# A change to a kernel

A Trainium2 kernel in Tile. Each change is traced through the code before it is run; then its result is given, and at the end why.

## The inputs

From the reference program:

~~~python
kernel_name = 'mk_xattn_seq_d4_seqx_r4_0c78a6'
~~~

The reference program's inputs, by name, type and shape:

~~~text
x: float32 [8, 256, 512]
ctx_2048: float32 [8, 256, 512]
mask_BxS2_bf1: bool [8, 256]
mask_Bx1xSxS2_ff0: float32 [8, 1, 256, 256]
L0_xattn_ln1_w: float32 [512]
L0_xattn_ln1_b: float32 [512]
L0_xattn_q_w: float32 [512, 512]
L0_xattn_q_b: float32 [512]
L0_xattn_k_w: float32 [512, 512]
L0_xattn_k_b: float32 [512]
L0_xattn_v_w: float32 [512, 512]
L0_xattn_v_b: float32 [512]
L0_xattn_cproj_w: float32 [512, 512]
L0_xattn_cproj_b: float32 [512]
L0_xattn_ln2_w: float32 [512]
L0_xattn_ln2_b: float32 [512]
L0_xattn_fc_w: float32 [512, 2048]
L0_xattn_fc_b: float32 [2048]
L0_xattn_proj_w: float32 [2048, 512]
L0_xattn_proj_b: float32 [512]
L1_xattn_w_q: float32 [512, 512]
L1_xattn_w_k: float32 [512, 512]
L1_xattn_w_v: float32 [512, 512]
L1_xattn_w_o: float32 [512, 512]
L1_xattn_alpha: float32 []
L2_xattn_Wq: float32 [512, 512]
L2_xattn_bq: float32 [512]
L2_xattn_Wk: float32 [512, 128]
L2_xattn_bk: float32 [128]
L2_xattn_Wv: float32 [512, 128]
L2_xattn_bv: float32 [128]
L2_xattn_Wo: float32 [512, 512]
L2_xattn_bo: float32 [512]
L2_xattn_gamma: float32 [512]
L2_xattn_beta: float32 [512]
L3_xattn_Wq: float32 [512, 512]
L3_xattn_Wk: float32 [512, 512]
L3_xattn_Wv: float32 [512, 512]
L3_xattn_Wo: float32 [512, 512]
L3_xattn_ln_gamma: float32 [512]
L3_xattn_ln_beta: float32 [512]
L3_xattn_gate: float32 [1]
~~~

## The kernel

This version passes the check below. Parts that the changes do not touch are left out, as marked.

~~~python
from contextlib import ExitStack
import concourse.bass as bass
import concourse.tile as tile
from concourse import mybir
from concourse.masks import make_identity
from concourse._compat import with_exitstack
F = mybir.dt.float32
R = mybir.dt.float32r
U8 = mybir.dt.uint8
AF = mybir.ActivationFunctionType
ALU = mybir.AluOpType
AX = mybir.AxisListType
PSUM = bass.MemoryType.PSUM
STAGE = 4
P = 128
D = 512
PASSES = ((0, 0), (0, 1), (1, 0))
MMUS = 1.0 / 2400.0
B0, B0E = 6.2, 9.0
B2, B3 = 9.0, 5.5
LEAD = 5
N3, NFA = 0, 5
PRIO = 100
BURST = 4000
EL2 = 18.0
GA, GC = 0.044715, 0.7978845608028654
COLS = [
# ... lines 28 to 30 left out
COFF = {}
# ... lines 32 to 35 left out
NCOL = _o
ROWS = ["cproj_b", "proj_b", "bo2", "g2", "b2", "bv2r"]
WORDS = dict(a=2048, b=1024, c=512, v=1536)
def S(s):
    o = []
    for p in s.split(","):
        k, r = p[0], p[1:].split("-")
        o += [f"{k}{i}" for i in range(int(r[0]), int(r[-1]) + 1)]
    return o
SMALL = dict(sm1=8, st6=4, negm=3, mhl3=3, mhl=2, mx=2, mT=3)
C0_SB = dict(wk="a0-1", wv="a6-7", wq="a8-9", xs="a2-5", x8="a10-11", stg="b0-2", nat="b3-6", vo="b7-8,v0",
             h="b9-10", xt="c0-3", bc="c4-5", m="c6-8")
A0_SB = dict(stack="a12-15", wc="a0-1", w8="a2-5", x8="a10-11", at="a6-7", stg="b3,b4,b6",
             P="b5,b0-2", V="v1,v0", vo="b7", nat="b8,b9", h="b10", hc="c0-3", xt="c4-7", bc="c8")
FA_SB = dict(fw="a8-9", pw="a2-3", gs="a4-5", ys="a10-11", stg="b3,b4,b6", hl="c0-3", hr="b7-8", xt="c0-3", x32="c4-7", bc="b9")
FF_SB = dict(fw="a12-13,a8-9", pw="a14-15,a2-3", gs="a0-1,a4-5", ys="a10-11", stg="b3,b4,v1,b1", hl="b10,b5",
             hr="b6,v0,b7,b8", xt="c0-1,c4-7", bc="c8")
L_SB = dict(wq="a12-13", wo="a0-1", ws="a8-9,a2", x8="a4", cx="a5,a3", ec="a6", pk="a7", at="a10-11", stack="a14-15",
            ks="b0,b1", P="b2,b6,b7", nat="b3,b4", h="b5,b10,b9,b8", nd="c0-1", V4="c4", xt="c2", p1="c8",
            bc="c5-7", V="c3", va="v0", vb="v1")
L3_SB = dict(L_SB, wk="a8-9", wv="a2,a6", x8="a4-5", st5="a3", vo="b3,b4", V="v0-1",
             xt="c2", x32="c8")
ALLP = list(range(8))
PH_PS = dict(pp=[0, 1, 2], sm=[3, 4], st=[5, 6], av=[7])
@with_exitstack
def tile_xattn_stack(
# ... lines 62 to 84 left out
    w2v: bass.AP,
    w2o: bass.AP,
    w3qT: bass.AP,
    w3kT: bass.AP,
# ... lines 89 to 91 left out
):
    nc = tc.nc
    NTOK = x.shape[0]
    NB = NTOK // 256
    NG = NB // 2
    ctx.enter_context(nc.allow_non_contiguous_dma(reason="small strided loads"))
    const = ctx.enter_context(tc.tile_pool(name="const", bufs=1))
    pool = ctx.enter_context(tc.tile_pool(name="slots", bufs=1, reuse_waits="tile"))
    banks = ctx.enter_context(tc.tile_pool(name="banks", bufs=1, space=PSUM, reuse_waits="tile"))
    uid = [0]
    used = {}
    def nm(s):
        uid[0] += 1
        return f"{s}_{uid[0]}"
    class Phase:
        def __init__(self, sb, ps):
            self.sb = {k: S(v) for k, v in sb.items()}
            self.ps = ps
        def _next(self, ring):
            k = tuple(ring)
            used[k] = used.get(k, -1) + 1
            return ring[used[k] % len(ring)]
        def T(self, shape, dt, tag):
            shape = list(shape)
            if tag in SMALL:
                return pool.tile(shape, dt, tag=tag, bufs=SMALL[tag], name=nm(tag))
            s = self._next(self.sb[tag])
            words = WORDS[s[0]]
            t = pool.tile([P, words], dt, tag=s, bufs=1, name=nm(tag))
            n = 1
            for d in shape[1:]:
                n *= d
            assert n <= words, (tag, s, shape)
            t = t[: shape[0], :n]
            if len(shape) > 2:
                names = [f"d{i}" for i in range(1, len(shape))]
                t = t.rearrange(
                    f"p ({' '.join(names)}) -> p {' '.join(names)}", **{k: d for k, d in zip(names[1:], shape[2:])}
                )
            return t
        def T8(self, tag="x8"):
            t = self.T([P, 2, 2, 2, 256], R, tag)
            return [t[:, 0], t[:, 1]]
        def PS(self, tag):
            b = self._next(self.ps[tag])
            return banks.tile([P, D], F, tag=f"bank{b}", bufs=1, name=nm(tag))
    def dram(shape, name):
        return tc.dram_tile(shape, F, name=nm(name))
    def fp(ap):
        return ap.bitcast(F)
    ident = const.tile([P, P], F, name="ident")
    make_identity(nc, ident)
    mhalf = const.tile([P, 4], F, name="mhalf")
    nc.gpsimd.memset(mhalf, -0.5)
    def split(stg, w, scale=None, lo=None):
        lo = lo or nc.gpsimd
        if scale is None:
            nc.scalar.copy(w[:, 0], stg)
            lo.tensor_tensor(w[:, 1], stg, fp(w[:, 0]), ALU.subtract)
        else:
            nc.scalar.activation(w[:, 0], stg, AF.Copy, scale=scale)
            nc.vector.scalar_tensor_tensor(w[:, 1], stg, scale, fp(w[:, 0]), ALU.mult, ALU.subtract)
    def load_w(ph, src, tag, scale=None, lo=None, stag="stg"):
        ws = []
        v = src.rearrange("(i k p) n -> i p k n", k=2, p=P)
        n = src.shape[1]
        for i in range(v.shape[0]):
            stg = ph.T([P, 2, n], F, stag)
            nc.sync.dma_start(out=stg, in_=v[i])
            w = ph.T([P, 2, 2, n], R, tag)
            split(stg, w, scale, lo)
            ws.append(w)
        return ws
    def load_hl(ph, drs, tag):
        ws = []
        for d in drs:
            w = ph.T([P, 2, 2, D], R, tag)
            nc.sync.dma_start(out=fp(w), in_=d)
            ws.append(w)
        return ws
    def sel(ws, j, kc):
        return ws[kc // 2][:, j, kc % 2, :]
    def feat_steps(pt, ws, ft, xs, n):
        k = 0
        for kc in range(4):
            for wj, xj in PASSES:
                nc.tensor.matmul(
                    pt[:, :n],
                    lhsT=sel(ws, wj, kc)[:, ft * P : (ft + 1) * P],
                    rhs=sel(xs, xj, kc),
                    start=(k == 0),
                    stop=(k == 11),
                )
                k += 1
                yield
    def tok_steps(pt, xs, tt, ws, n):
        k = 0
        for kc in range(4):
            for xj, wj in PASSES:
                nc.tensor.matmul(
                    pt[:, :n],
                    lhsT=sel(xs, xj, kc)[:, tt * P : (tt + 1) * P],
                    rhs=sel(ws, wj, kc),
                    start=(k == 0),
                    stop=(k == 11),
                )
                k += 1
                yield
    def feat_mm(pt, ws, ft, xs, n=D):
        run(feat_steps(pt, ws, ft, xs, n))
        return 12 * n * MMUS
    def tok_mm(pt, xs, tt, ws, n=D):
        run(tok_steps(pt, xs, tt, ws, n))
        return 12 * n * MMUS
    def feat_g(pt, ws, ft, xs, n=D):
        yield from halves(feat_steps(pt, ws, ft, xs, n), 6 * n * MMUS)
    def tok_g(pt, xs, tt, ws, n=D):
        yield from halves(tok_steps(pt, xs, tt, ws, n), 6 * n * MMUS)
    def halves(gen, us):
        for k, _ in enumerate(gen):
            if k == 5:
                yield Open(us)
    def run(gen):
        while True:
            try:
                next(gen)
            except StopIteration as e:
                return e.value
    def mix(ga, gb, wa=1.0, wb=1.0):
        t = [0.0, 0.0]
        g = [ga, gb]
        w = [wa, wb]
        live = [True, True]
        while any(live):
# ... lines 226 to 236 left out
        def __init__(self):
            self.q = []
            self.now = 0.0
            self.acc = 0.0
            self.step = 0
            self.even = False
            self.open = None
            self.ran = []
        def add(self, gen, hot=False):
            e = [gen, 0.0]
            if hot:
                self.q.insert(sum(1 for x in self.q if x[2]), e + [True])
            else:
                self.q.append(e + [False])
            return gen
        def tick(self, us, budget):
            self.now += us
            self.acc = min(self.acc + budget, 8.0)
            self.ran = []
            while self.acc > 0.0 and self.one():
                pass
        def one(self):
            if self.open:
                self.adv(self.open)
                return True
            for again in (False, True):
                for e in self.q:
                    if e[1] <= self.now and (not self.even or again and self.acc > 1.4 or e not in self.ran):
                        self.ran.append(e)
                        self.adv(e)
                        return True
            return False
        def adv(self, e):
            try:
                c = next(e[0])
            except StopIteration:
                self.q.remove(e)
                return
            self.open = e if isinstance(c, Open) else None
            if c < 0.0:
                e[1] = self.now - c
            else:
                self.now += c
                self.acc -= c
        def until(self, cond):
            n = 0
            while not cond():
                self.adv(self.open or self.q[n % len(self.q)])
                n += 1
                assert n < 9000
            if self.even:
                self.acc = 0.0
        def drain(self):
            while self.q:
                self.ran = []
                if not self.one():
                    self.now = min(e[1] for e in self.q)
    fill = Fillers()
    def layer_norm_tiles(ph, tiles, eps):
# ... lines 296 to 301 left out
        rs = ph.T([P, n], F, "sm1")
        nc.gpsimd.tensor_scalar(rs, mv[:, :, 1], eps, None, ALU.add)
        nc.gpsimd.tensor_tensor(rs, rs, mhalf[:, 0:n], ALU.pow)
        for i, t in enumerate(tiles):
            nc.vector.tensor_scalar(t, t, mv[:, i, 0:1], rs[:, i : i + 1], ALU.subtract, ALU.mult)
        return tiles
    def to_feat(*a, **k):
        return run(to_feat_g(*a, **k))
    def to_feat_g(ph, tiles, w=None, b=None, tag="x8"):
        n = len(tiles)
        N = n * P
        m = 4 // n
        xs = ph.T8(tag) if n == 2 else [ph.T([P, 2, 2, N], R, tag) for _ in range(2)]
        for k0 in range(0, 4, m):
# ... lines 316 to 327 left out
            else:
# ... lines 329 to 331 left out
                nc.scalar.copy(hi, x32)
                nc.gpsimd.tensor_tensor(lo, x32, fp(hi), ALU.subtract)
            if k0 + m < 4:
                yield TR
        return xs
    def feat_out(ph, b, xs, wq, qd, biases):
        g, bb = divmod(b, 2)
        for f2 in range(2):
# ... lines 340 to 344 left out
            c += feat_mm(pt[:, 256:512], wq, 2 * f2 + 1, xs, n=256)
            nat = ph.T([P, 2, 2, 256], R, "nat")
            p3 = pt.rearrange("p (i t) -> p i t", i=2)
            if biases is None:
                nc.scalar.copy(nat[:, :, 0, :], p3)
                nc.vector.tensor_tensor(nat[:, :, 1, :], p3, fp(nat[:, :, 0, :]), ALU.subtract)
            else:
                for i in range(2):
                    hi, lo = nat[:, i, 0, :], nat[:, i, 1, :]
                    bias = biases[:, 2 * f2 + i : 2 * f2 + i + 1]
                    nc.scalar.activation(hi, p3[:, i], AF.Identity, bias=bias)
                    nc.vector.scalar_tensor_tensor(lo, p3[:, i], bias, fp(hi), ALU.add, ALU.subtract)
            if qd is q2d:
                d6 = q2d[b][f2].rearrange("i (s r) h t -> s (r h) i t", s=3)
                for s, j in enumerate((0, 1, 0)):
                    nc.sync.dma_start(out=d6[s], in_=fp(nat[:, :, j]))
            else:
                for i in range(2):
                    nc.sync.dma_start(out=qd[g][2 * f2 + i][bb].rearrange("j p t -> p j t"), in_=fp(nat[:, i]))
            yield c
    class Pair(list):
        def free(self):
            free_h.append(self.slot)
    def load_pair(ph, src, tag="h"):
        if ph.sb[tag][0][0] == "b":
            t = ph.T([P, 2, D], F, tag)
            nc.sync.dma_start(out=t, in_=src)
            return [t[:, 0], t[:, 1]]
        ts = []
        for i in range(2):
            t = ph.T([P, D], F, tag)
            nc.sync.dma_start(out=t, in_=src[:, i])
            ts.append(t)
        return ts
    class Lazy:
        def __init__(self, ph):
            self.ph, self.t = ph, None
        def __getitem__(self, i):
            if self.t is None:
                self.t = self.ph.T8("at")
            return self.t[i]
    free_h = []
    def take_pair(ph, src):
        s = free_h.pop(0)
        t = pool.tile([P, WORDS[s[0]]], F, tag=s, bufs=1, name=nm("h"))[:, : 2 * D].rearrange("p (i d) -> p i d", i=2)
        nc.sync.dma_start(out=t, in_=src)
        r = Pair([t[:, 0], t[:, 1]])
        r.slot = s
        return r
    def nat_d(name):
        return [[dram([2, 2, P, 256], name) for _ in range(4)] for _ in range(NG)]
    xp = x.rearrange("(b i p) d -> b p i d", i=2, p=P)
    cp_ = ctxn.rearrange("(b i p) d -> b p i d", i=2, p=P)
    outp = out.rearrange("(b i p) d -> b p i d", i=2, p=P)
    hd = [dram([P, 2, D], "hd") for _ in range(NB)]
    h1d = [dram([P, 2, D], "h1d") for _ in range(NB)]
    h2d = [dram([P, 2, D], "h2d") for _ in range(NB)]
    k0d, q0d, k3d, q3d = (nat_d(n) for n in ("k0d", "q0d", "k3d", "q3d"))
    v0d = [dram([P, 2, 768], "v0d") for _ in range(NB)]
    v3d = [dram([P, 2, 768], "v3d") for _ in range(NB)]
    q2d = [[dram([2, 96, 4, 256], "q2d") for _ in range(2)] for _ in range(NB)]
    k2d = [dram([96, 4, 2, 256], "k2d") for _ in range(4)]
    avd = [[dram([P, D], "avd") for _ in range(4)] for _ in range(NB)]
    med = [dram([P, 2, 2, D], "med") for _ in range(2)]
    wkvd = dram([P, 2, 2, D], "wkvd")
    mnd = [dram([P, 2, 2, D], "mnd") for _ in range(2)]
    ph1 = Phase(C0_SB, dict(pp=ALLP))
    def load_ctx(ph, g):
        xs = []
        v = ctxT[:, g * D : (g + 1) * D].rearrange("(i k p) n -> i p k n", k=2, p=P)
        for i in range(2):
            stg = ph.T([P, 2, D], F, "stg")
            nc.sync.dma_start(out=stg, in_=v[i])
            t = ph.T([P, 2, 2, D], R, "xs")
            split(stg, t, None, nc.vector)
            xs.append(t)
        return xs
# ... lines 422 to 425 left out
    for i in range(2):
        for src, o, tag in ((wkv, sws, "nat"), (ctv, sxs, "stg")):
            o.append(ph1.T([P, 2, D], F, tag))
            nc.sync.dma_start(out=o[i], in_=src[i])
# ... lines 430 to 435 left out
    colst = const.tile([P, NCOL], F, name="colst")
    nc.sync.dma_start(out=colst, in_=cols_in)
    scal = const.tile([P, 2], F, name="scal")
# ... lines 439 to 445 left out
    anyv = const.tile([NB, 1], F, name="anyv")
    nc.vector.tensor_reduce(anyv, mrow, AX.X, ALU.max)
    anyv_d = dram([NB, 1], "anyv_d")
    nc.sync.dma_start(out=anyv_d, in_=anyv)
    anyb = const.tile([P, NB], F, name="anyb")
    nc.sync.dma_start(out=anyb, in_=anyv_d.rearrange("b o -> o b").to_broadcast([P, NB]))
    mrow_d = dram([NB, 256], "mrow_d")
    nc.sync.dma_start(out=mrow_d, in_=mrow)
    mb0_d = dram([NB, 256], "mb0_d")
    nc.sync.dma_start(out=mb0_d, in_=fp(mb0))
    def cols(name):
        o, n = COFF[name]
        return colst[:, o : o + n]
    def col(name, i):
        return cols(name)[:, i : i + 1]
    def bcrow(ph, name):
        t = ph.T([P, D], F, "bc")
        i = ROWS.index(name)
        nc.sync.dma_start(out=t, in_=rows_in[i : i + 1, :].to_broadcast([P, D]))
        return t
    SC32 = 1.0 / 32.0**0.5
    qbs = const.tile([P, 4], F, name="qbs")
    nc.vector.tensor_scalar(qbs, cols("qb0"), SC32, None, ALU.mult)
    def values(ph, xs, tts, wv, vd):
        for kt in range(2):
            pt = ph.PS("pp")
            c = tok_mm(pt, xs, tts + kt, wv)
            V = ph.T([P, 8, 3, 32], F, "vo")
            nc.gpsimd.memset(V[:, :, 1, :], 1.0)
            nc.scalar.copy(V[:, :, 0:3:2, :], pt.rearrange("p (v x d) -> p v x d", x=2, d=32))
            nc.sync.dma_start(out=vd[:, kt], in_=V.rearrange("p v x d -> p (v x d)"))
            yield c
    TR = 8 * 2 * P * MMUS
    class Features:
        def __init__(self, ph, src, w, bias, tag):
            self.__dict__.update(ph=ph, w=w, bias=bias)
            self.hs = load_pair(ph, src, tag)
        def make(self):
            layer_norm_tiles(self.ph, self.hs, 1e-5)
            return to_feat(self.ph, self.hs, self.w, self.bias)
    def kv0(g, xs):
# ... lines 487 to 490 left out
        for ft in range(4):
# ... lines 492 to 494 left out
            nc.vector.scalar_tensor_tensor(k32, pt, col("kb0", ft), mbc, ALU.add, ALU.mult)
            nat = ph1.T([P, 2, 2, 256], R, "nat")
            k3 = k32.rearrange("p (b t) -> p b t", b=2)
            nc.scalar.copy(nat[:, :, 0, :], k3)
            nc.gpsimd.tensor_tensor(nat[:, :, 1, :], k3, fp(nat[:, :, 0, :]), ALU.subtract)
            nc.sync.dma_start(
                out=k0d[g][ft].rearrange("b j p t -> p (b j) t"), in_=fp(nat.rearrange("p b j t -> p (b j) t"))
            )
            yield c
        for bb in range(2):
            yield from values(ph1, xs, 2 * bb, wv, v0d[2 * g + bb])
    wv = load_w(ph1, wv0, "wv")
    wv_lo = [i for i in nc.cur_bb.bb.instructions if i.engine == mybir.EngineType.Pool][-1]
    run(kv0(0, xs0))
    wq = load_w(ph1, wq0, "wq", scale=SC32)
    fs = [Features(ph1, xp[b], "l1w", "l1b", "h") for b in range(2)]
    xs1 = load_ctx(ph1, 1)
# ... lines 512 to 517 left out
        def __init__(self, ts):
            self.ts = ts
            self.i = -1
        def next(self):
            self.i += 1
            return self.ts[self.i % len(self.ts)]
    def flat(t):
        return fp(t).rearrange("p h t -> p (h t)")
    class Burst:
        def __enter__(self):
            self.prev = None
            return self
        def __call__(self, o, lhsT, rhs, start, stop):
            def mm():
                self.prev = nc.tensor.matmul(
                    o, lhsT=lhsT, rhs=rhs, start=start, stop=stop, skip_group_check=True
                ).ins
            if self.prev is None:
                mm()
            else:
                with tc.issue_after(self.prev), tc.high_priority(BURST):
                    mm()
        def __exit__(self, *a):
            return False
    class Mha:
        NCH = 4
        US = 0.6
        ELAG = 2.0
        def __init__(self, ph, st, b, ft, qd, kd, vbias):
            self.__dict__.update(ph=ph, st=st, b=b, ft=ft, vbias=vbias)
            g, bb = divmod(b, 2)
            self.qv = qd[g][ft][bb].rearrange("j (d h) t -> (j d) (h t)", h=4)
            self.kv = kd[g][ft][bb].rearrange("j (d h) t -> (j d) (h t)", h=4)
        def load(self):
            b = self.b
            self.qs, self.ks = self.st.next(), self.st.next()
            qf, kf = flat(self.qs), flat(self.ks)
            nc.sync.dma_start(out=kf[0:32], in_=self.kv[0:32])
            nc.sync.dma_start(out=kf[32:96], in_=self.kv)
            nc.sync.dma_start(out=qf[0:64], in_=self.qv)
            nc.sync.dma_start(out=qf[64:96], in_=self.qv[0:32])
            nc.sync.dma_start(
                out=fp(self.ks)[96:97], in_=mb0_d[b : b + 1, :].unsqueeze(1).to_broadcast([1, 4, 256])
            )
        def A(self, h):
# ... lines 563 to 577 left out
            if h == 3:
                m = self.mhl = ph.T([P, 2, 8], R, "mhl3")
                nc.gpsimd.tensor_copy(m[:, 0], self.negm)
                nc.gpsimd.tensor_tensor(m[:, 1], self.negm, fp(m[:, 0]), ALU.subtract)
        def B(self):
            ph = self.ph
            mp = ph.PS("pp")
            nc.tensor.transpose(mp[0:16, 0:P], fp(self.mhl.rearrange("p j c -> p (j c)")), ident)
            mT = ph.T([32, P], R, "mT")[0:16]
            nc.scalar.copy(mT, mp[0:16, 0:P])
            nc.sync.dma_start(out=flat(self.qs)[97:99], in_=fp(mT))
# ... lines 589 to 610 left out
        def AV(self, kt):
            av, ft = self.av, self.ft
            with Burst() as mm:
                for h in (2, 3, 0, 1):
                    v = 192 * ft + 96 * (h // 2) + 64 * (h % 2)
                    mm(av[32 * h : 32 * h + 32, 0:256], self.V[:, kt, v : v + 32], self.ps[kt][:, h], kt == 0, False)
                for h in (2, 3, 0, 1):
                    v = 192 * ft + 32
                    mm(av[32 * h : 32 * h + 32, 256:512], self.V[:, kt, v : v + 32], self.ps[kt][:, h], False, kt == 1)
        def D(self):
# ... lines 621 to 631 left out
            if self.vbias is None:
                nc.scalar.copy(hi, o)
                nc.gpsimd.tensor_tensor(lo, o, fp(hi), ALU.subtract)
            else:
                bias = col(self.vbias, ft)
                nc.scalar.activation(hi, o, AF.Identity, bias=bias)
                nc.vector.scalar_tensor_tensor(lo, o, bias, fp(hi), ALU.add, ALU.subtract)
        def E(self):
            pass
    def pipeline(units, before, after, budget, ordered=lambda t: False):
# ... lines 642 to 644 left out
        def keep_order(first):
            for x in nc.cur_bb.bb.instructions[first:]:
                if x.engine == mybir.EngineType.PE:
                    if prev[0] is not None:
                        tc.add_manual_dep(
                            x,
                            prev[0].name,
                            mybir.DependencyInfo(mybir.DependencyClass.NoSync, mybir.DependencyReason.DATA),
                            reason="keep_order",
                        )
                    prev[0] = x
        def finish(e):
            units[e].D()
            late.append((fill.now + units[e].ELAG, e))
# ... lines 659 to 703 left out
    tg = const.tile([P, 1], F, name="tg")
    nc.scalar.activation(tg, scal[:, 1:2], AF.Tanh)
    tc.keep_in_program_order(nc.scalar.preload_act_table_set("natural_log_exp_and_others"))
    def stacks(ph, tag, n):
        o = []
        for _ in range(n):
            t = ph.T([P, 2, 4, 256], R, tag)
            o += [t[:, 0], t[:, 1]]
        return o
    st0 = stacks(ph2, "stack", 4)
    with tc.issue_after(wv_lo):
        for t in st0:
            nc.gpsimd.memset(fp(t[96:P]), 1.0)
    def proj(ph, b, at, wo, tiles, out_tile):
        for tt in range(2):
            pt = ph.PS("pp")
            c = tok_mm(pt, at, tt, wo)
            out_tile(b, tt, pt, tiles[tt])
            yield c
    def a0_in(b):
        ts = load_pair(ph2, xp[b])
        for t in ts:
            nc.gpsimd.tensor_tensor(t, t, cb, ALU.add)
        return ts
    def a0_out(b, tt, pt, t):
        nc.vector.tensor_tensor(t, pt, t, ALU.add)
        nc.sync.dma_start(out=hd[b][:, tt], in_=t)
        done0[0] += tt
    def fold(ph, wa, wb, dr):
        for jc in range(4):
            pt = ph.PS("pp")
            c = feat_mm(pt, wa, jc, wb)
            nat = ph.T([P, 2, D], R, "nat")
            nc.scalar.copy(nat[:, 0], pt)
            nc.vector.tensor_tensor(nat[:, 1], pt, fp(nat[:, 0]), ALU.subtract)
            nc.sync.dma_start(out=dr[jc // 2][:, :, jc % 2, :], in_=fp(nat))
            yield c
    done0, kv0n, tanh_table = [0], [False], [False]
    q0n = [2]
    l3w = {}
    def l0_x(b):
        return Features(ph2, xp[b], "l1w", "l1b", "hc")
    def l3_x(b):
        return Features(ph2, cp_[b], "lng", "lnb", "hc")
    def done_by(g):
        while done0[0] < 2 * g + 2:
            yield -1.0
    def a0_fill():
# ... lines 752 to 757 left out
        for i, (f, b) in enumerate(jobs):
            if N3 and f is l0_x and b == NB - 2:
                l3w["k"] = load_w(ph2, w3kT, "w8")
            if f is l3_x and b == 0:
                l3w["v"] = load_w(ph2, w3vT, "w8")
            if i + 2 < len(jobs):
                loaded.append(jobs[i + 2][0](jobs[i + 2][1]))
# ... lines 765 to 782 left out
    def fold_all():
        for i, src in enumerate((w2k, w2v)):
            for k, t in enumerate(load_w(ph2, src, "w8")):
                nc.sync.dma_start(out=wkvd[:, i, k], in_=fp(t.rearrange("p j k n -> p (j k n)")))
        wa, wb = load_w(ph2, w1k, "w8"), load_w(ph2, w1q, "w8")
        yield 0.0
        yield from fold(ph2, wa, wb, med)
        wa, wb = load_w(ph2, w1v, "w8"), load_w(ph2, w1oT, "w8")
        yield from fold(ph2, wa, wb, mnd)
    units0 = [Mha(ph2, Ring(st0), b, ft, q0d, k0d, "vb0") for b in range(NB) for ft in range(4)]
# ... lines 793 to 795 left out
    def a0_before(t):
# ... lines 797 to 800 left out
        if t == 4:
            wcs["w"] = load_w(ph2, wc0, "wc")
        if t % 4 == 0:
            fill.until(lambda: done0[0] >= b - 1)
            V = ph2.T([P, 2, 768], F, "V")
# ... lines 806 to 809 left out
    def a0_after(t):
        if t % 4 == 1:
            res[t // 4] = a0_in(t // 4)
        if t % 4 == 3:
            last_ = t // 4 == NB - 1
            fill.add(proj(ph2, t // 4, units0[t].at, wcs["w"], res[t // 4], a0_out), hot=not last_)
    ph3 = Phase(FF_SB, dict(pp=ALLP))
    class FeedForward:
        def __init__(self):
            self.ph = Phase(FA_SB, PH_PS)
            self.n = 0
            self.fc = 0
            self.w = {}
        def load_h(self, g, tag):
            return load_pair(self.ph, hd[2 * g], tag) + load_pair(self.ph, hd[2 * g + 1], tag)
        def feats(self, hs):
            return to_feat(self.ph, layer_norm_tiles(self.ph, hs, 1e-5), "l2w", "l2b", tag="ys")
        def load(self, n):
            if n < 4 * NG:
                j = n % 4
                self.w[n] = (
                    load_w(self.ph, wfc[:, j * D : (j + 1) * D], "fw", lo=nc.gpsimd),
                    load_w(self.ph, wpr[j * D : (j + 1) * D, :], "pw", lo=nc.vector),
                )
        def start(self):
            self.pb = bcrow(self.ph, "proj_b")
            self.load(0)
            self.ys = self.feats(self.load_h(0, "hl"))
            yield 4 * TR
        def steps(self, m):
            for _ in range(m):
# ... lines 841 to 846 left out
                if j == 0:
                    self.hs = self.load_h(g, "hr")
                    for t in self.hs:
                        nc.gpsimd.tensor_tensor(t, t, self.pb, ALU.add)
                hs = self.hs
                fw, pw = self.w.pop(n)
                more = j == 3 and g + 1 < NG
                if more and self.ph is ph3:
                    nxt = self.load_h(g + 1, "hl")
                gs = [self.ph.T([P, 2, 2, D], R, "gs") for _ in range(2)]
                for ic in range(4):
                    pt = self.ph.PS("pp")
                    c = feat_mm(pt, fw, ic, self.ys)
                    b = col("fcb", 4 * j + ic)
                    u, v = self.ph.T([P, D], F, "xt"), self.ph.T([P, D], F, "xt")
                    nc.scalar.activation(u, pt, AF.Identity, bias=b)
                    nc.scalar.activation(v, pt, AF.Square, bias=b)
                    nc.vector.scalar_tensor_tensor(v, v, 1.0 / GA, u, ALU.add, ALU.mult)
                    nc.scalar.activation(v, v, AF.Tanh, scale=GC * GA)
                    nc.vector.scalar_tensor_tensor(u, v, 1.0, u, ALU.add, ALU.mult)
                    hi, lo = sel(gs, 0, ic), sel(gs, 1, ic)
                    nc.scalar.copy(hi, u)
                    nc.gpsimd.tensor_tensor(lo, u, fp(hi), ALU.subtract)
                    if ic == 3:
                        self.fc = n + 1
                    yield c
                if more:
                    if self.ph is not ph3:
                        nxt = self.load_h(g + 1, "hl")
                    layer_norm_tiles(self.ph, nxt, 1e-5)
                for tt in range(4):
                    pt = self.ph.PS("pp")
                    c = tok_mm(pt, gs, tt, pw)
                    nc.vector.scalar_tensor_tensor(hs[tt], pt, 0.5, hs[tt], ALU.mult, ALU.add)
                    if j == 3:
                        b, i = 2 * g + tt // 2, tt % 2
                        nc.sync.dma_start(out=h1d[b][:, i] if STAGE > 1 else outp[b][:, i], in_=hs[tt])
                    if more and tt == (1 if self.ph is ph3 else 3):
                        self.ys = to_feat(self.ph, nxt, "l2w", "l2b", tag="ys")
                    if tt == 3:
                        self.n = n + 1
                    yield c
    ff = FeedForward()
    cb = bcrow(ph2, "cproj_b")
    fill.add(a0_fill())
    pipeline(units0, a0_before, a0_after, lambda t: B0 if 2 <= t < len(units0) else B0E)
    fill.drain()
    ff.ph = ph3
    run(ff.steps((4 * NG if STAGE == 1 else 4 * NG - 1) - ff.n))
    if STAGE == 1:
        return
    ph3.ps = PH_PS
    free_h += S(L_SB["h"])
    ph5, ph6 = Phase(L_SB, PH_PS), Phase(L3_SB, PH_PS)
    bq25 = const.tile([P, 4], F, name="bq25")
    nc.gpsimd.tensor_scalar(bq25, cols("bq2"), 0.25, None, ALU.mult)
    w2od = dram([D, D], "w2od")
    for x_ in range(2):
        nc.sync.dma_start(
            out=w2od.rearrange("(c r x) n -> x c r n", r=16, x=2)[x_],
            in_=w2o.rearrange("(c x r) n -> x c r n", x=2, r=16)[x_],
        )
    zero = ph5.T([96, 2048], F, "ws")
    nc.gpsimd.memset(zero, 0.0)
    for t in k2d:
        nc.sync.dma_start(out=t.rearrange("r f u t -> r (f u t)"), in_=zero)
    keep = {}
    def kept(tag):
        if tag not in keep:
            keep[tag] = ph5.T([P, WORDS[ph5.sb[tag][0][0]]], F, tag)
        return keep[tag]
    class Context:
        def __init__(self, b):
            self.b = b
        def load(self):
            b = self.b
            self.we = load_hl(ph5, med, "ws")
            self.xs = ph5.T8("cx")
            stg = ph5.T([P, 2, 2, 256], F, "nat")
            nc.sync.dma_start(
                out=stg.rearrange("p i k n -> p (i k) n"),
                in_=ctxT[:, b * 256 : (b + 1) * 256].rearrange("(i p) n -> p i n", p=P),
            )
            for i in range(2):
                split(stg[:, i], self.xs[i])
            (w,) = load_hl(ph5, [wkvd], "ws")
            w = w.rearrange("p i s (j k n) -> p (i s) j k n", j=2, k=2)
            self.wk = [w[:, 0], w[:, 1]]
            self.wv = [w[:, 2], w[:, 3]]
        def scores_side(self, i):
            self.es = kept("ec")[:, 0:1024].rearrange("p (k t) -> p k t", k=4)
            pt = ph5.PS("pp")
            c = feat_mm(pt[:, 0:256], self.we, 2 * i, self.xs, n=256)
            yield Open(c)
            feat_mm(pt[:, 256:512], self.we, 2 * i + 1, self.xs, n=256)
            nc.scalar.copy(self.es[:, 2 * i : 2 * i + 2], pt.rearrange("p (k t) -> p k t", k=2))
            if i:
                self.wn = load_hl(ph5, mnd, "ws")
            yield c
        def kv(self):
            b, xs = self.b, self.xs
            pt = ph5.PS("pp")
            c = feat_mm(pt, self.wk, 0, xs, n=256)
            nat = ph5.T([P, 2, 2, 256], R, "nat")
            hi, lo = nat[:, 0, 0, :], nat[:, 0, 1, :]
            nc.scalar.activation(hi, pt[:, 0:256], AF.Identity, bias=col("bk2", 0))
            nc.vector.scalar_tensor_tensor(lo, pt[:, 0:256], col("bk2", 0), fp(hi), ALU.add, ALU.subtract)
            for s, j in enumerate((0, 0, 1)):
                for u in range(2):
                    r = 32 * s + 16 * u
                    nc.sync.dma_start(
                        out=k2d[b % 4][r : r + 16, :, u, :].rearrange("d f t -> (d f) t"),
                        in_=fp(nat[64 * u : 64 * u + 64, 0, j]),
                    )
            yield c
            pt = ph5.PS("pp")
            for kt in range(2):
                c = tok_mm(pt[:, kt * P : (kt + 1) * P], xs, kt, self.wv, n=P)
            tag = ("V", "vb", "va", "V4")[b % 4]
            vo = kept(tag)[:, 1024:] if tag[0] == "v" else kept(tag)
            self.vo = vo.rearrange("p (k v d) -> p k v d", k=2, v=8)
            nc.gpsimd.memset(self.vo[:, :, :, 16:32], 1.0)
            for kt in range(2):
                nc.vector.tensor_tensor(
# ... lines 971 to 976 left out
        def rows(self, kt):
            self.cp = kept("ec")[:, 1024:].rearrange("p (k n) -> p k n", k=2)
            pt = ph5.PS("pp")
            yield from tok_g(pt, self.xs, kt, self.wn)
            nc.scalar.copy(self.cp[:, kt, :], pt)
            yield 6 * D * MMUS
    class L1:
        def __init__(self, b):
            self.b = b
        def load(self):
            self.hs = hts[self.b] = take_pair(ph5, h1d[self.b])
        def features(self):
            self.xs = ph5.T([P, 4, 256], F, "x8")
            for k0 in range(0, 4, 2):
                pt = ph5.PS("pp")
                for k in range(2):
                    for i, t in enumerate(self.hs):
                        nc.tensor.transpose(
                            pt[:, (2 * k + i) * P : (2 * k + i + 1) * P], t[:, (k0 + k) * P : (k0 + k + 1) * P], ident
                        )
                nc.scalar.copy(self.xs[:, k0 : k0 + 2], pt.rearrange("p (k t) -> p k t", k=2))
                yield TR
# ... lines 999 to 1030 left out
        def transpose(self):
            tp = ph5.PS("pp")
            for kt in range(2):
                for qt in range(2):
                    nc.tensor.transpose(
                        tp[:, kt * 256 + qt * P : kt * 256 + (qt + 1) * P],
                        self.p1[:, qt, kt * P : (kt + 1) * P],
                        ident,
                    )
            self.pT = ph5.T([P, 2, 256], F, "nat")
            nc.scalar.copy(self.pT, tp.rearrange("p (k t) -> p k t", k=2))
        def output(self, cp):
# ... lines 1043 to 1056 left out
    POOL_ADDS = ((0, 1), (1, 1), (2, 1), (3, 1))
    class Gqa:
        NCH = 4
        US = 0.8
        ELAG = EL2
        def __init__(self, st, kst, b, ft):
            self.__dict__.update(ph=ph5, st=st, kst=kst, b=b, ft=ft)
        def load(self):
            self.qs, self.ks = self.st.next(), self.kst.next()
            b, (f2, i) = self.b, divmod(self.ft, 2)
            nc.sync.dma_start(out=flat(self.qs)[0:96], in_=q2d[b][f2][i].rearrange("r h t -> r (h t)"))
            nc.sync.dma_start(out=fp(self.ks)[0:96], in_=k2d[b % 4][:, self.ft])
        def A(self, h):
            ph = self.ph
# ... lines 1071 to 1101 left out
        def B(self):
            ph = self.ph
            mp = ph.PS("pp")
            nc.tensor.transpose(mp[0:32, 0:P], fp(self.mhl.rearrange("p u j c -> p (u j c)")), ident)
            mT = ph.T([32, P], R, "mT")
            nc.scalar.copy(mT, mp[0:32, 0:P])
            nc.sync.dma_start(out=flat(self.qs)[96:100], in_=fp(mT))
        def probs(self):
            last["p"] = (last.get("p", -1) + 1) % 5
            if last["p"] % 2:
                h = 1024 * (last["p"] // 2)
                return kept("pk")[:, h : h + 1024].rearrange("p (u h t) -> p u h t", u=2, h=2)
            return ph5.T([P, 2, 2, 256], F, "P")
        def C(self, i):
            ph = self.ph
            kt, hp = divmod(i, 2)
            if i == 0:
                self.ps = []
            p = self.probs()
            for u in range(2):
                pt = ph.PS("st")
                nc.tensor.matmul(
                    pt,
                    lhsT=self.ks[0:100, u, kt * P : (kt + 1) * P],
                    rhs=self.qs[0:100, 2 * hp : 2 * hp + 2, :].rearrange("p h t -> p (h t)"),
                    start=True,
                    stop=True,
                )
                am = self.amT[:, kt, :].unsqueeze(1).to_broadcast([P, 2, 256])
                p3 = pt.rearrange("p (h t) -> p h t", h=2)
                if (i, u) in POOL_ADDS:
                    nc.scalar.copy(p[:, u], p3)
                    last["pool"] = nc.gpsimd.tensor_tensor(p[:, u], p[:, u], am, ALU.add).ins
                else:
                    nc.vector.tensor_tensor(p[:, u], p3, am, ALU.add)
            pf = p.rearrange("p u h t -> p (u h t)")
            last["act"] = nc.scalar.activation(pf, pf, AF.Exp).ins
            self.ps.append(p)
        def AV(self):
            with Burst() as mm:
                for kt in (1, 0):
                    for hp in (1, 0):
                        for u in range(2):
                            g = 2 * u + hp
                            mm(
                                self.av[32 * g : 32 * g + 32, :],
                                self.vo[:, kt, 2 * self.ft + u, :],
                                self.ps[2 * kt + hp][:, u].rearrange("p h t -> p (h t)"),
                                kt == 1,
                                kt == 0,
                            )
        def D(self):
            self.av = self.ph.PS("av")
            self.AV()
            done2[0] += 1
            ph = self.ph
            b, ft = self.b, self.ft
            avs = ph.T([P, D], F, "xt")
            nc.scalar.copy(avs, self.av)
            nc.sync.dma_start(out=avd[b][ft], in_=avs)
            self.nd = ph.T([P, 2, 256], F, "nd")
            dv = avd[b][ft].rearrange("(g n r) (x t) -> n g r x t", g=4, n=2, x=2)
            for n in range(2):
                nc.sync.dma_start(out=self.nd[:, n, :], in_=dv[n])
        def E(self):
            with tc.issue_after(last["act"]), tc.issue_after(last["pool"]):
                self.E_()
        def E_(self):
            nd, ft = self.nd, self.ft
            nc.scalar.activation(nd[:, 1, :], nd[:, 1, :], AF.Ln)
            nc.scalar.activation(nd[:, 1, :], nd[:, 1, :], AF.Exp, scale=-1.0)
            nc.gpsimd.tensor_tensor(nd[:, 0, :], nd[:, 0, :], nd[:, 1, :], ALU.mult)
            hi, lo = self.at[ft // 2][:, 0, ft % 2, :], self.at[ft // 2][:, 1, ft % 2, :]
            nc.gpsimd.tensor_copy(hi, nd[:, 0, :])
            nc.gpsimd.tensor_tensor(lo, nd[:, 0, :], fp(hi), ALU.subtract)
    hts, vos, rows = {}, {}, {}
    wts = {}
    posted = set()
    ready, k3n, done2 = [0], [N3], [0]
    def l12_fill():
        c = Context(0)
        c.load()
        a = L1(0)
        a.load()
        for i in range(2):
            yield from c.scores_side(i)
        yield from a.features()
        yield from a.scores(c.es)
        yield from c.kv()
        a.transpose()
        for kt in range(2):
            yield from c.rows(kt)
        yield from a.output(c.cp)
        vos[0] = c.vo
        while ff.fc < 4 * NG:
            yield -0.5
        wts["q2"] = load_w(ph5, w2q, "wq", scale=0.25, stag="nat")
        xs = to_feat(ph5, hts[0])
        rows["bo"], rows["g"], rows["b"] = (bcrow(ph5, n) for n in ("bo2", "g2", "b2"))
        for t in hts[0]:
            nc.gpsimd.tensor_tensor(t, t, rows["bo"], ALU.add)
        yield 2 * TR
        c = Context(1)
        c.load()
        a = L1(1)
        a.load()
        yield from feat_out(ph5, 0, xs, wts["q2"], q2d, bq25)
        ready[0] += 1
        for i in range(2):
            yield from c.scores_side(i)
        yield from c.kv()
        yield from a.features()
        for kt in range(2):
            yield from c.rows(kt)
        prog.update(side=1, rows=1, score=0, out=0)
        vos[1] = c.vo
        ctxs[1] = c
        fill.add(context_fill())
        for b in range(1, NB):
# ... lines 1221 to 1233 left out
            for t in hts[b]:
                nc.gpsimd.tensor_tensor(t, t, rows["bo"], ALU.add)
            yield TR
            if b + 1 < NB:
# ... lines 1238 to 1240 left out
                a.load()
            yield from feat_out(ph5, b, xs, wts["q2"], q2d, bq25)
            ready[0] += 1
        fill.add(l3_fill())
# ... lines 1245 to 1261 left out
                yield from d.rows(kt)
            prog["rows"] = b
    def l3_fill():
        w = dict(
            q=load_w(ph6, w3qT, "wq", scale=SC32, stag="nat"),
            k=load_w(ph6, w3kT, "wk", stag="nat"),
            v=load_w(ph6, w3vT, "wv", stag="nat"),
        )
        nq, nk = 0, N3
        def multiply(job):
            kind, b, xs = job
            if kind == "q":
                yield from feat_out(ph6, b, xs, w["q"], q3d, None)
                ready[0] += 1
            else:
                yield from feat_out(ph6, b, xs, w["k"], k3d, None)
                yield from values(ph6, xs, 0, w["v"], v3d[b])
                k3n[0] += 1
        made = loaded = None
        while True:
            job = None
            if not free_h:
                pass
            elif nq < NB and nq in posted and (nq <= nk or nk == NB):
                job = ("q", nq, take_pair(ph6, h2d[nq]))
                nq += 1
            elif nk < NB and nk <= nq + 3:
                job = ("k", nk, take_pair(ph6, cp_[nk]))
                nk += 1
            if not (job or made or loaded):
                if nq == nk == NB:
                    return
                yield -1.0
                continue
            nxt = None
            if loaded:
                kind, b, hs = loaded
                if kind == "k":
                    layer_norm_tiles(ph6, hs, 1e-5)
                nxt = (kind, b, to_feat(ph6, hs, *(("lng", "lnb") if kind == "k" else ())))
                hs.free()
                yield 2 * TR
            if made:
                yield from multiply(made)
            made, loaded = nxt, job
    def l2_post(b, at):
        hb = hts[b]
        for tt in range(2):
            pt = ph5.PS("pp")
            yield from tok_g(pt, at, tt, wts["o2"])
            nc.vector.tensor_tensor(hb[tt], pt, hb[tt], ALU.add)
            yield 6 * D * MMUS
        ys = layer_norm_tiles(ph5, hb, 1e-6)
        for tt in range(2):
            nc.gpsimd.tensor_tensor(ys[tt], ys[tt], rows["g"], ALU.mult)
            nc.gpsimd.tensor_tensor(ys[tt], ys[tt], rows["b"], ALU.add)
            nc.sync.dma_start(out=h2d[b][:, tt], in_=ys[tt])
        hb.free()
        posted.add(b)
        if b == NB - 1:
            wts["o3"] = load_w(ph5, w3oT, "wo", stag="nat")
    gco = const.tile([P, NB], F, name="gco")
    nc.vector.reciprocal(gco, anyb)
    nc.vector.tensor_tensor(gco, gco, anyb, ALU.mult)
    nc.vector.tensor_scalar(gco, gco, tg, None, ALU.mult)
    def a3_out(b, tt, pt, t):
        nc.vector.scalar_tensor_tensor(t, pt, gco[:, b : b + 1], t, ALU.mult, ALU.add)
        nc.sync.dma_start(out=outp[b][:, tt], in_=t)
        if tt:
            res[b].free()
    n2 = 4 * NB
    bvr = const.tile([P, P], F, name="bvr")
    nc.sync.dma_start(out=bvr, in_=rows_in[5:6, 0:P].to_broadcast([P, P]))
    fill.add(mix(ff.steps(1), l12_fill()))
    fill.even = True
    fill.until(lambda: ff.n == 4 * NG)
    tc.keep_in_program_order(nc.scalar.preload_act_table_set("natural_log_exp_and_others"))
    st = stacks(ph5, "stack", 2)
    kst = [ph5.T([P, 4, 256], R, "ks") for _ in range(2)]
    one = const.tile([4, 256], F, name="one")
    nc.gpsimd.memset(one, 1.0)
    for t in kst:
        nc.gpsimd.memset(fp(t), 0.0)
        for i in range(4):
            u = i % 2
            nc.sync.dma_start(out=fp(t)[96 + 2 * u : 98 + 2 * u, i, :], in_=one[0:2])
    for t in st:
        nc.gpsimd.memset(fp(t[96:P]), 0.0)
    ring2 = Ring(st)
    ringk = Ring([t[:, 2 * i : 2 * i + 2] for t in kst for i in range(2)])
    ring3 = Ring([])
    units = [Gqa(ring2, ringk, b, ft) for b in range(NB) for ft in range(4)]
    units += [Mha(ph6, ring3, b, ft, q3d, k3d, None) for b in range(NB) for ft in range(4)]
    def before2(t):
        if t % 4:
            return
        b = t // 4
        fill.until(lambda: ready[0] > b)
        if b == 0:
            wts["o2"] = load_w(ph5, w2od, "wo", stag="nat")
        m = kept(("va", "vb")[b % 2])[:, 0:1024].rearrange("p (i k n) -> p i k n", i=2, k=2)
        am, amT = m[:, 0], m[:, 1]
        nc.sync.dma_start(out=am, in_=amask[b].rearrange("(q p) k -> p q k", p=P))
        nc.sync.dma_start(out=amT, in_=amaskT[b].rearrange("(q p) k -> p q k", p=P))
        at = Lazy(ph5)
        for ft in range(4):
            units[t + ft].__dict__.update(am=am, amT=amT, vo=vos[b], at=at)
    def before3(t):
        b, ft = divmod(t - n2, 4)
        if b == 1 and ft == 0:
            free_h.append("a7")
        if b == 0:
            if ft == 0:
                ring3.ts = stacks(ph6, "st5", 1) + [st[0], st[1], kst[0], st[2], st[3], kst[1]]
            for t_ in ring3.ts[2 * ft : 2 * ft + 2]:
                nc.gpsimd.memset(fp(t_[96:P]), 1.0)
        if ft == 0:
            fill.until(lambda: ready[0] > NB + b and k3n[0] > b)
            V = ph6.T([P, 2, 768], F, "V")
            nc.sync.dma_start(out=V, in_=v3d[b])
            at = Lazy(ph5)
            for i in range(4):
                units[t + i].__dict__.update(V=V, at=at)
    def after(t):
        b = (t % n2) // 4
        if t >= n2 and t % 4 == 1:
            res[b] = take_pair(ph6, h2d[b])
        if t % 4 == 3:
            if t < n2:
                fill.add(l2_post(b, units[t].at), hot=True)
            else:
                fill.until(lambda: "o3" in wts)
                fill.add(proj(ph5, b, units[t].at, wts["o3"], res[b], a3_out), hot=True)
    pipeline(
        units,
        lambda t: before2(t) if t < n2 else before3(t),
        after,
        lambda t: (10.0 if t < 3 else B2) if t < n2 else B3,
        lambda t: 2 <= t < n2 - 6,
    )
    fill.drain()
_OUTS = [((8, 256, 512), "float32")]
def _layout(inputs):
    import numpy as np
    g = {k: np.asarray(v) for k, v in inputs.items()}
    def c(a):
        return np.ascontiguousarray(a)
    def headw(w):
        return c(w.reshape(512, 4, 4, 32).transpose(0, 1, 3, 2).reshape(512, 512))
    def vcol(v, n):
        return v.reshape(n, 128).T
    def headv(v):
        return v.reshape(4, 4, 32).transpose(0, 2, 1).reshape(4, 128).T
    nb = g["x"].shape[0]
    L0, L1, L2, L3 = "L0_xattn_", "L1_xattn_", "L2_xattn_", "L3_xattn_"
    colp = {
        "qb0": headv(g[L0 + "q_b"]),
        "kb0": headv(g[L0 + "k_b"]),
        "vb0": vcol(g[L0 + "v_b"], 4),
        "l1w": vcol(g[L0 + "ln1_w"], 4),
        "l1b": vcol(g[L0 + "ln1_b"], 4),
        "l2w": vcol(g[L0 + "ln2_w"], 4),
        "l2b": vcol(g[L0 + "ln2_b"], 4),
        "fcb": vcol(g[L0 + "fc_b"], 16),
        "bq2": g[L2 + "bq"].reshape(4, 2, 4, 16).transpose(0, 1, 3, 2).reshape(4, 128).T,
        "bk2": g[L2 + "bk"].reshape(4, 2, 16).transpose(1, 2, 0).reshape(128, 1),
        "lng": vcol(g[L3 + "ln_gamma"], 4),
        "lnb": vcol(g[L3 + "ln_beta"], 4),
    }
    cols = c(np.concatenate([colp[n] for n, _ in COLS], axis=1))
    pad = np.zeros((512,), np.float32)
    pad[:128] = g[L2 + "bv"]
    rows = c(np.stack([g[L0 + "cproj_b"], g[L0 + "proj_b"], g[L2 + "bo"], g[L2 + "gamma"], g[L2 + "beta"], pad]))
    scal = c(np.stack([g[L1 + "alpha"].reshape(1), g[L3 + "gate"].reshape(1)], axis=1))
    ctx = g["ctx_2048"].reshape(nb * 256, 512)
    am = g["mask_Bx1xSxS2_ff0"].reshape(nb, 256, 256)
    w2q = g[L2 + "Wq"].reshape(512, 4, 2, 4, 16).transpose(0, 1, 2, 4, 3).reshape(512, 512)
    w2k = g[L2 + "Wk"].reshape(512, 4, 2, 16).transpose(0, 2, 3, 1).reshape(512, 128)
    return {
        "x": c(g["x"].reshape(nb * 256, 512)),
        "ctxn": c(ctx),
        "ctxT": c(ctx.T),
        "kmask": c(g["mask_BxS2_bf1"]).view(np.int32),
        "amask": c(am),
        "amaskT": c(am.transpose(0, 2, 1)),
        "cols": cols,
        "rows": rows,
        "scal": scal,
        "wq0": headw(g[L0 + "q_w"]),
        "wk0": headw(g[L0 + "k_w"]),
        "wv0": c(g[L0 + "v_w"]),
        "wc0": c(g[L0 + "cproj_w"]),
        "wfc": c(g[L0 + "fc_w"]),
        "wpr": c(g[L0 + "proj_w"]),
        "w1q": c(g[L1 + "w_q"]),
        "w1k": c(g[L1 + "w_k"]),
        "w1v": c(g[L1 + "w_v"]),
        "w1oT": c(g[L1 + "w_o"].T),
        "w2q": c(w2q),
        "w2k": c(w2k),
        "w2v": c(g[L2 + "Wv"]),
        "w2o": c(g[L2 + "Wo"]),
        "w3qT": headw(g[L3 + "Wq"].T),
        "w3kT": headw(g[L3 + "Wk"].T),
        "w3vT": c(g[L3 + "Wv"].T),
        "w3oT": c(g[L3 + "Wo"].T),
    }
def kernel(**inputs):
    import numpy as _np
    import concourse.bacc as _bacc
    import concourse.tile as _tile
    from concourse import mybir as _mybir
    from concourse.bass_utils import run_bass_kernel_spmd as _run
    nc = _bacc.Bacc("TRN2", target_bir_lowering=False, num_devices=1)
    shape = _np.asarray(inputs["x"]).shape
    arrays, args = {}, []
    for name, a in _layout(inputs).items():
        arrays[f"in_{name}_dram"] = a
        args.append(
            nc.dram_tensor(f"in_{name}_dram", a.shape, _mybir.dt.from_np(a.dtype), kind="ExternalInput").ap()
        )
    ntok = shape[0] * shape[1]
    args.append(nc.dram_tensor("out_0_dram", (ntok, shape[2]), _mybir.dt.float32, kind="ExternalOutput").ap())
    with _tile.TileContext(nc, schedule_with_timeline_sim=True) as tc:
        tile_xattn_stack(tc, *args)
    r = _run(nc, [arrays], core_ids=[0])
    return r.results[0]["out_0_dram"].reshape(shape)
~~~

## The check

Each version is built for the chip and then run in the instruction-level simulator with its race detector on. The run must end, and the outputs must be finite and agree with the reference within bounds. A version can fail by a data race, a semaphore race, a deadlock, NaN or inf, wrong values, a read of memory that it has not written, or a refusal by the build. The simulator fills memory that was never written with NaN and refuses most reads of bytes that still belong to an earlier tile. Tile gives a tile its slot at its first write; tiles of one tag take their slots in the order in which the code first writes them, while other ready work may be reordered; a deadlock over slots is found when the kernel is built.

## Change 1, to the kernel above

~~~diff
--- before.py
+++ after.py
@@ -166,7 +166,7 @@
         ws = []
         for d in drs:
             w = ph.T([P, 2, 2, D], R, tag)
-            nc.sync.dma_start(out=fp(w), in_=d)
+            nc.gpsimd.dma_start(out=fp(w), in_=d)
             ws.append(w)
         return ws
     def sel(ws, j, kc):
@@ -900,16 +900,6 @@
     ph5, ph6 = Phase(L_SB, PH_PS), Phase(L3_SB, PH_PS)
     bq25 = const.tile([P, 4], F, name="bq25")
     nc.gpsimd.tensor_scalar(bq25, cols("bq2"), 0.25, None, ALU.mult)
-    w2od = dram([D, D], "w2od")
-    for x_ in range(2):
-        nc.sync.dma_start(
-            out=w2od.rearrange("(c r x) n -> x c r n", r=16, x=2)[x_],
-            in_=w2o.rearrange("(c x r) n -> x c r n", x=2, r=16)[x_],
-        )
-    zero = ph5.T([96, 2048], F, "ws")
-    nc.gpsimd.memset(zero, 0.0)
-    for t in k2d:
-        nc.sync.dma_start(out=t.rearrange("r f u t -> r (f u t)"), in_=zero)
     keep = {}
     def kept(tag):
         if tag not in keep:
@@ -1160,7 +1150,7 @@
             nc.scalar.copy(avs, self.av)
             nc.sync.dma_start(out=avd[b][ft], in_=avs)
             self.nd = ph.T([P, 2, 256], F, "nd")
-            dv = avd[b][ft].rearrange("(g n r) (x t) -> n g r x t", g=4, n=2, x=2)
+            dv = avd[b][ft].rearrange("(g n r) (x t) -> n (r x) g t", g=4, n=2, x=2)
             for n in range(2):
                 nc.sync.dma_start(out=self.nd[:, n, :], in_=dv[n])
         def E(self):
@@ -1315,7 +1305,7 @@
         for tt in range(2):
             nc.gpsimd.tensor_tensor(ys[tt], ys[tt], rows["g"], ALU.mult)
             nc.gpsimd.tensor_tensor(ys[tt], ys[tt], rows["b"], ALU.add)
-            nc.sync.dma_start(out=h2d[b][:, tt], in_=ys[tt])
+            nc.gpsimd.dma_start(out=h2d[b][:, tt], in_=ys[tt])
         hb.free()
         posted.add(b)
         if b == NB - 1:
@@ -1358,7 +1348,7 @@
         b = t // 4
         fill.until(lambda: ready[0] > b)
         if b == 0:
-            wts["o2"] = load_w(ph5, w2od, "wo", stag="nat")
+            wts["o2"] = load_w(ph5, w2o, "wo", stag="nat")
         m = kept(("va", "vb")[b % 2])[:, 0:1024].rearrange("p (i k n) -> p i k n", i=2, k=2)
         am, amT = m[:, 0], m[:, 1]
         nc.sync.dma_start(out=am, in_=amask[b].rearrange("(q p) k -> p q k", p=P))
@@ -1460,7 +1450,7 @@
         "w2q": c(w2q),
         "w2k": c(w2k),
         "w2v": c(g[L2 + "Wv"]),
-        "w2o": c(g[L2 + "Wo"]),
+        "w2o": c(g[L2 + "Wo"].reshape(4, 4, 2, 16, 512).transpose(0, 3, 2, 1, 4).reshape(512, 512)),
         "w3qT": headw(g[L3 + "Wq"].T),
         "w3kT": headw(g[L3 + "Wk"].T),
         "w3vT": c(g[L3 + "Wv"].T),
~~~

### Trace

1. The diff, in order.
 - `load_hl`: the loads of `med`, `wkvd` and `mnd` move from `nc.sync` to `nc.gpsimd`; tag `ws` (ring a8, a9, a2).
 - Setup: removes DRAM `w2od` and its two DMAs, the tile `zero` (tag `ws`), its memset, and four DMAs filling each `k2d`.
 - `Gqa.D`: the view of `avd` read into `nd` becomes `n (r x) g t`.
 - `l2_post`: the store of `h2d` moves to gpsimd.
 - `before2`: `wts["o2"]` comes from `w2o`.
 - `_layout`: the host permutes the rows of `w2o`.

2. `load_hl`. Is the DMA legal from gpsimd? The destination is `fp(w)`, float32. `med`, `wkvd` and `mnd` come from `dram(...)`, which uses F. No cast, no transpose and no PSUM is involved. Each tile has 2·2·512 = 2048 words on 128 partitions, the size of an `a` slot. `wkvd` is written by `fold_all` as `[:, i, k]`, and `fold` writes `med` and `mnd` under those names. Ordering between a sync store and a gpsimd load needs a semaphore wait; tracked DRAM tiles receive one from Tile. No fault here.

3. The permutation of `nd`. In `Gqa.AV`, the output block starts at partition 32·g, g = 2u + hp. The 512 columns hold two heads, x = 0 and 1, each of 256 tokens. Thus an `avd` row is 32g + 16n + r, and a column is 256x + t.
 The old view orders partitions as g, r, x: p = 32g + 2r + x. The new view orders (r x), g: p = 8r + 4x + g.
 Can `(r x)` be grouped? r has a step of 512 elements and x has a step of 256 with count 2, so they merge into 32 steps of 256. The view `dv[n]` has shape [32, 4, 256], 32768 elements, matching `nd[:, n, :]`, [128, 256]. As before, the DRAM side has split leading dimensions and the SBUF side keeps its 128 partitions.
 Both n = 0 (numerator) and n = 1 (denominator) use the same order, so the multiply in `E_` still pairs equal heads.

4. Does the weight follow? The old `w2od` row (c r x) took `w2o` row (c x r), with c = 4·ft + g: target 128ft + 32g + 2r + x, source 128ft + 32g + 16x + r. The new host reshape is (4, 4, 2, 16, 512), axes ft, g, x, r. Transpose (0, 3, 2, 1, 4) gives ft, r, x, g: target 128ft + 8r + 4x + g, the same source row.
 First row: ft = g = x = r = 0 gives 0 from 0. Middle: ft = 1, g = 2, x = 1, r = 5 gives 128 + 40 + 4 + 2 = 174, and `nd` puts that value on partition 46 of ft 1. Last: ft = 3, g = 3, x = 1, r = 15 gives 384 + 120 + 4 + 3 = 511. The two hunks agree. `load_w(ph5, w2o, "wo", stag="nat")` receives a [512, 512] input, so shape and producer hold.

5. `h2d` from gpsimd. `ys[tt]` is F and `h2d` is F. The preceding writers are `nc.gpsimd.tensor_tensor` instructions; the store depends on the second one, and a reader, `take_pair(ph6, h2d[nq])`, is made after `posted.add(b)`. Tile orders both through its access history, including the slot's later reuse. The queue change removes no named wait.

6. The removed block. Tile `zero` took the first `ws` trip: a8, then `we` in a9 and a2. Now `we` is in a8 and a9, `wkvd` in a2, and `mnd` in a8 and a9. Does the shift block a slot? The old order also waited for a8, a9 and a2 around the last feed-forward block. The body of `steps` is partly left out, so exact overlap cannot be traced; nothing printed shows a cycle.

7. What else did `zero` supply? Its DMAs filled every element of each `k2d` tile, shape [96, 4, 2, 256]. The remaining printed writer is `Context.kv`:
 `r = 32 * s + 16 * u`
 `out=k2d[b % 4][r : r + 16, :, u, :]`.
 Trips: s = 0, u = 0 writes rows 0-15 with plane 0. s = 0, u = 1 writes rows 16-31 with plane 1. s = 1 writes rows 32-47 with plane 0 and rows 48-63 with plane 1. s = 2 writes rows 64-79 with plane 0 and rows 80-95 with plane 1.
 Six stores of 16·4·256 = 16384 elements make 98304. The tile has 96·4·2·256 = 196608. Half has no writer: rows 0-15, 32-47, 64-79 of plane 1, and rows 16-31, 48-63, 80-95 of plane 0.

8. Is the unwritten half read? `Gqa.load` has
 `nc.sync.dma_start(out=fp(self.ks)[0:96], in_=k2d[b % 4][:, self.ft])`.
 This takes all 96 rows and both planes, [96, 2, 256]. At b = 0, ft = 0, partition 0 of plane 1 comes from an address that `kv` never touches. Batches 4 to 7 reuse the four tiles with the same addresses, so the holes stay.

9. Could the `kst` memset cover them? `nc.gpsimd.memset(fp(t), 0.0)` clears SBUF first, but the load overwrites partitions 0-95 whole, holes included. It protects only rows 96-99.

10. Could the matmul skip them? `Gqa.C` uses `lhsT=self.ks[0:100, u, kt * P : (kt + 1) * P]`, all 100 contraction rows for each u. The zeros selected one key group; a NaN there times any query value is NaN in every score column. The holes come from fresh `dram(...)` tiles, which the simulator fills with NaN. `Gqa.A` is left out; `C` alone suffices. The scores then pass through `AF.Exp` and the AV product to the output.

11. Weighing. The re-layout of Wo and `nd` is consistent, and both queue moves hold. The certain fault, on every schedule, is the loss of zeros in `k2d`: half of each tile is loaded unwritten into the matmul. The cause is an unwritten read, but the printed check describes such memory as NaN-filled, so the expected first report is a NaN at layer 2's keys and scores. Category G is the nearest alternative.

Verdict before the run: it produces NaN or inf (chance of passing: 4 in 100).

### Result

The version produced NaN or inf.

~~~text
NonfiniteError: k2d_121_193 has 24576 nan elements, 50%
~~~

## Trying a fix

Steps 7 and 8 found this fault. In `k2d_121_193`, one load of [96, 2, 256] holds 49152 elements, and its unwritten half is the reported 24576, 50%. The deleted zero fill must return; only it supplies both planes of all four tiles before `kv` writes.

~~~diff
--- before.py
+++ after.py
@@ -901,4 +901,8 @@
     bq25 = const.tile([P, 4], F, name="bq25")
     nc.gpsimd.tensor_scalar(bq25, cols("bq2"), 0.25, None, ALU.mult)
+    zero = ph5.T([96, 2048], F, "ws")
+    nc.gpsimd.memset(zero, 0.0)
+    for t in k2d:
+        nc.sync.dma_start(out=t.rearrange("r f u t -> r (f u t)"), in_=zero)
     keep = {}
     def kept(tag):
~~~

Each `k2d` tile again gets 96·2048 zeros before `kv` overwrites its half, so the key load reads defined data. `zero` takes a8 and restores the old `ws` order, with no added space. The remaining risk is a fault behind the NaN: the gpsimd queue moves or the permuted `nd` and `w2o`. The index arithmetic of both sides agrees, and Tile tracks the queue moves, so a pass is likely. Chance of passing: 88 in 100.

The patched version passed the check.

The run confirms that with the zeros back the check passes, with the new `nd` order, `w2o` and both queue moves in place; the patched version was not run on a chip. The patch cures the fault and gives up only the removal of the fill. "must return" is too strong: the zeros are needed, but `Gqa.load` could instead copy only the written blocks into the cleared `kst`. No hunk was tested alone.

## Why change 1 failed

The rule comes from the statement of the check: memory that was never written is NaN, in DRAM scratch as well. A load may take only elements that some store has written. Before the change, the `zero` stores filled each `k2d` tile whole, and `kv` then wrote its half over them.

A chip would likely be harmed too (not run). `lhsT=self.ks[0:100, u, ...]` contracts all the rows against live queries, so whatever DRAM held would enter the scores.

The trace in hindsight. The forecast was right, by the real cause. Steps 7 and 8 decided it, and the message's count bears them out.

Step 9 is false in "It protects only rows 96-99": the memset clears all 128 partitions, the load replaces 0-95, and `one` is stored over half of rows 96-99. Zeros stay on the other half and on 100-127. Its conclusion for rows 0-95 stands.

Steps 3 and 4 recount correctly, and the patched version keeps that layout and both queue moves. Step 6 rested on left-out lines of `steps`; the pass settles that restored `zero` causes no deadlock over slots. The failing version ended in a NaN report from the simulator, so its build found no such deadlock without `zero` either.

To carry over. When a change removes a zero fill of a DRAM scratch tensor, count the elements that the remaining stores write against those that each load reads, and see whether the matmul contracts over the rest.
